# A change to a kernel

A Trainium2 kernel in raw Bass. Each change is traced through the code before it is run; then its result is given, and at the end why.

## The inputs

From the reference program:

~~~python
kernel_name = 'mk_seq_preln_d1_jaxref_r8_2ebc8a'
_drawn_inputs = setup_inputs
def setup_inputs(seed: int=0):
    np.random.seed(seed)
    _w = jnp.asarray
    def _L0_attn_setup():
        import jax, jax.numpy as jnp
        import numpy as np
        HIDDEN = 256
        N_HEADS = 16
        HEAD_DIM = HIDDEN // N_HEADS
        def rotate_half(x):
            x1, x2 = jnp.split(x, 2, axis=-1)
            return jnp.concatenate([-x2, x1], axis=-1)
        key = jax.random.key(seed)
        k0, k1, k2, k3, k4 = jax.random.split(key, 5)
        B, S = (1, 256)
        scale = 1.0 / np.sqrt(HIDDEN)
        return {'hidden_states': jax.random.normal(k0, (B, S, HIDDEN), dtype=jnp.float32), 'Wq': jax.random.normal(k1, (HIDDEN, HIDDEN), dtype=jnp.float32) * scale, 'Wk': jax.random.normal(k2, (HIDDEN, HIDDEN), dtype=jnp.float32) * scale, 'Wv': jax.random.normal(k3, (HIDDEN, HIDDEN), dtype=jnp.float32) * scale, 'Wo': jax.random.normal(k4, (HIDDEN, HIDDEN), dtype=jnp.float32) * scale, 'gate': jnp.zeros((1, N_HEADS, 1, 1), dtype=jnp.float32)}
    _L0_attn_in = _L0_attn_setup()
    def _L0_ffn_setup():
        import jax, jax.numpy as jnp
        import numpy as np
        B, S, D, H = (4, 256, 256, 1024)
        def fwht(x):
            orig_shape = x.shape
            n = orig_shape[-1]
            x = x.reshape(-1, n)
            h = 1
            while h < n:
                xb = x.reshape(-1, n // (2 * h), 2, h)
                a = xb[:, :, 0, :]
                b = xb[:, :, 1, :]
                x = jnp.stack([a + b, a - b], axis=2).reshape(-1, n)
                h *= 2
            scale = jnp.asarray(1.0 / np.sqrt(n), dtype=x.dtype)
            return (x * scale).reshape(orig_shape)
        key = jax.random.key(seed)
        kx, k1, k2, k3 = jax.random.split(key, 4)
        x = jax.random.normal(kx, (B, S, D), dtype=jnp.float32)
        W1 = jax.random.normal(k1, (H, D), dtype=jnp.float32) * (1.0 / np.sqrt(D))
        W2 = jax.random.normal(k2, (D, H), dtype=jnp.float32) * (1.0 / np.sqrt(H))
        W3 = jax.random.normal(k3, (H, D), dtype=jnp.float32) * (1.0 / np.sqrt(D))
        return {'x': x, 'W1': W1, 'W2': W2, 'W3': W3}
    _L0_ffn_in = _L0_ffn_setup()
    _d = {'L0_attn_hidden_states': _L0_attn_in['hidden_states'], 'L0_attn_Wq': _L0_attn_in['Wq'], 'L0_attn_Wk': _L0_attn_in['Wk'], 'L0_attn_Wv': _L0_attn_in['Wv'], 'L0_attn_Wo': _L0_attn_in['Wo'], 'L0_attn_gate': _L0_attn_in['gate'], 'L0_ffn_W1': _L0_ffn_in['W1'], 'L0_ffn_W2': _L0_ffn_in['W2'], 'L0_ffn_W3': _L0_ffn_in['W3']}
    _x0 = _d['L0_attn_hidden_states']
    _d['L0_attn_hidden_states'] = jax.random.normal(jax.random.fold_in(jax.random.key(seed), 1), (4, 256, 256), dtype=_x0.dtype)
    del _x0
    return _d
def setup_inputs(seed=0):
    import zlib
    import numpy as np
    out = dict(_drawn_inputs(seed))
    spreads = {'L0_attn_gate': (0.0, 2.0)}
    factors = {}
    for name, (base, spread) in spreads.items():
        noise = np.random.default_rng([zlib.crc32(name.encode()), seed]).standard_normal(out[name].shape)
        drawn = base * np.exp(spread * noise) if base else spread * noise
        out[name] = jnp.asarray(drawn.astype(out[name].dtype))
    for name, factor in factors.items():
        out[name] = (out[name] * factor).astype(out[name].dtype)
    return out
~~~

## The kernel

This version passes the check below. Parts that the changes do not touch are left out, as marked.

~~~python
from contextlib import ExitStack
import numpy as np
import concourse.bass as bass
from concourse import mybir
F32 = mybir.dt.float32
F32R = mybir.dt.float32r
ALU = mybir.AluOpType
ACT = mybir.ActivationFunctionType
AX = mybir.AxisListType
P = 128
NB, S, D = 4, 256, 256
NH, HD = 16, 16
FF = 1024
TT = S // P
DC = D // P
FC = FF // P
NG = NH // 4
HH = NH // DC
STRIP = 32
VW = HD + 1
MAXROW = 64
EPS = 1e-5
SCALE = HD ** -0.5
C_ID, C_HAD, C_COS, C_SIN, C_MASK = 0, P, 2 * P, 2 * P + S, 2 * P + 2 * S
NCONST = C_MASK + HH
def shape_constants():
# ... lines 27 to 31 left out
    inv_freq = (1.0 / np.float32(10000.0) ** (np.arange(0, D, 2, dtype=np.float32) / np.float32(D))).astype(np.float32)
    inv_freq = inv_freq.reshape(HH, HD).T.reshape(P)
    angle = inv_freq[:, None] * np.arange(S, dtype=np.float32)[None, :]
    c = np.zeros((P, NCONST), np.float32)
    c[:, C_ID:C_ID + P] = np.eye(P)
    c[:, C_HAD:C_HAD + P] = 1 - 2 * parity
    c[:, C_COS:C_COS + S] = np.cos(angle)
# ... lines 39 to 44 stand in the diff
            return ctx.enter_context(nc.sbuf_tensor(name, shape, dt))
        def sem(name):
# ... lines 47 to 56 stand in the diff
        xs = sb("xs", [P, NB, TT, D])
        cst = sb("cst", [P, NCONST])
        ident = cst[:, C_ID:C_ID + P]
        had = cst[:, C_HAD:C_HAD + P]
        cos2 = cst[:, C_COS:C_COS + S].unsqueeze(1).broadcast_to([P, 2, S])
        sin2 = cst[:, C_SIN:C_SIN + S].unsqueeze(1).broadcast_to([P, 2, S])
        mask = cst[:, C_MASK:C_MASK + HH].unsqueeze(2).broadcast_to([P, HH, VW])
        wide_raw = sb("wide_raw", [P, 2, DC, FF])
        narrow_raw = sb("narrow_raw", [P, 2048])
# ... lines 66 to 73 stand in the diff
        w13_hi = sb("w13_hi", [P, 2, DC, FF], F32R)
# ... lines 75 to 81 stand in the diff
        rstd = sb("rstd", [P, TT])
        mhalf = sb("mhalf", [P, TT])
        xn = sb("xn", [P, TT, D])
        hT_hi = sb("hT_hi", [P, DC, S], F32R)
        hT_lo = sb("hT_lo", [P, DC, S], F32R)
        h2T_hi = sb("h2T_hi", [P, DC, S], F32R)
        h2T_lo = sb("h2T_lo", [P, DC, S], F32R)
        prod = sb("prod", [P, 4, 2, S])
        elu = prod[:, 0:2, :, :]
        roped = sb("roped", [P, DC, 2, S])
        part_hi = sb("part_hi", [P, DC, 2, S], F32R)
        part_lo = sb("part_lo", [P, DC, 2, S], F32R)
        feat = sb("feat", [P, DC, 2, S])
        q_stack = sb("q_stack", [P, NH, S], F32R)
# ... lines 96 to 134 stand in the diff
        ROUNDS = range(-1, NB + 1)
        def chunk(b, c):
# ... lines 137 to 146 stand in the diff
            if has(r - 1):
                LN_ORDER.append((2, r - 1))
            if has(r + 2):
                LN_ORDER.append((1, r + 2))
        LN = {key: n for n, key in enumerate(LN_ORDER)}
        def xn_read(n):
            which, b = LN_ORDER[n]
            return (hT_ps if which == 1 else h2T_ps), b + 1
        def butterfly(engine, s):
# ... lines 156 to 160 left out
            src, dst = ((w2_raw, w2_b), (w2_b, w2_raw), (w2_raw, w2_b))[s]
# ... lines 162 to 165 left out
        def _(sp):
# ... lines 167 to 169 left out
            for m, w in enumerate((wqT, wkT)):
                sp.dma_start(wqkv_raw[:, m], w.rearrange("(c p) n -> p c n", p=P)).then_inc(wqkv_in[m], 16)
            sp.dma_start(xs[:, 1], xv(x, 1)).then_inc(x_in[1], 16)
            for m, w in enumerate((w1T, w3T)):
                sp.dma_start(wide_raw[:, m], w.rearrange("(c p) n -> p c n", p=P)).then_inc(w13_in[m], 16)
            sp.wait_ge(wqkv_hi_s, 3)
            sp.wait_ge(wqkv_lo_s, 3)
# ... lines 177 to 191 stand in the diff
                    for m, s in slots:
                        sp.dma_start((q_stack, k_stack)[m][HD * s:HD * s + HD, HH * c:HH * c + HH, :].bitcast(F32),
                                     src[:, c, m, :].bitcast(F32)).then_inc(stack_in[c], 16)
            def load_max(b):
                sp.wait_ge(nm_lo_s, b + 1)
                sp.dma_start(q_stack[MAXROW + 1:MAXROW + 2, :, :].rearrange("o h (t n) -> o (h t) n", t=TT).bitcast(F32),
                             nmT_lo[:].bitcast(F32)).then_inc(maxrow_in, 16)
# ... lines 199 to 213 left out
        def _(act):
# ... lines 215 to 219 left out
            for m in range(3):
                act.wait_ge(wqkv_in[m], 16)
                act.activation(wqkv_hi[:, m], wqkv_raw[:, m], ACT.Copy).then_inc(wqkv_hi_s, 1)
            def evac_hT(b):
                act.wait_ge(hT_ps, b + 1)
                if b >= 1:
                    act.wait_ge(v_ps, b)
                act.activation(hT_hi[:], misc_bank[0][:], ACT.Copy).then_inc(hT_hi_s, 1)
# ... lines 228 to 234 stand in the diff
                if b < 2:
                    act.wait_ge(v_const, 4)
                else:
                    act.wait_ge(pv_group, NG * (b - 1))
                act.activation(v_strips[b % 2][:, :, :, 0:HD],
                               v_bank[b][:].rearrange("p t (h e) -> p t h e", e=HD), ACT.Copy).then_inc(v_sb, 1)
# ... lines 241 to 243 left out
            def evac_kfT(b):
                act.wait_ge(kfT_ps, b + 1)
# ... lines 246 to 258 stand in the diff
                    act.wait_ge(maxrow_in, 32 * b)
                act.activation(nmT_hi[:], pv_bank[0:TT * NH, 0, 0:P], ACT.Copy, scale=-1.0).then_inc(nm_hi_s, 1)
                act.wait_ge(nm_hi_s, b + 1)
                act.dma_start(q_stack[MAXROW:MAXROW + 1, :, :].rearrange("o h (t n) -> o (h t) n", t=TT).bitcast(F32),
                              nmT_hi[:].bitcast(F32)).then_inc(maxrow_in, 16)
            def exp_head(b, h):
                act.wait_ge(exp_ps, NH * b + h + 1)
                if NH * b + h >= 8:
# ... lines 267 to 281 stand in the diff
                    act.wait_ge(up_ps, FC * b)
                act.activation(h2T_hi[:], pv_bank[:], ACT.Copy).then_inc(h2T_hi_s, 1)
            def ffn_tanh(n):
                act.wait_ge(up_ps, n + 1)
                if n == 0:
                    act.wait_ge(w1_lo_s, 1)
# ... lines 288 to 304 left out
            def evac_hadamard(u):
                act.wait_ge(had_ps, u + 1)
                act.activation(w2_raw[:, 2 * u:2 * u + 2, :], exp_bank[u % 2][:], ACT.Copy, scale=1.0 / 64).then_inc(had_sb, 1)
            def split_w2():
                act.wait_ge(fly, 6)
                act.activation(w2_hi[:], w2_b, ACT.Copy).then_inc(w2_hi_s, 1)
            evac_hT(0)
# ... lines 312 to 323 stand in the diff
                if has(r - 2):
                    ffn_tanh(chunk(r - 2, 7))
# ... lines 326 to 333 left out
                if r < 0:
# ... lines 335 to 337 left out
                    evac_kfT(0)
                    evac_hadamard(1)
                    continue
                ffn_step(chunk(r - 1, 0))
                ffn_step(chunk(r - 1, 1))
# ... lines 343 to 351 stand in the diff
                        exp_head(r, h)
                    if h in (2, 6, 12):
                        ffn_step(chunk(r - 1, {2: 4, 6: 5, 12: 6}[h]))
                    if h == 5 and has(r + 1):
# ... lines 356 to 373 stand in the diff
        @block.gpsimd
        def _(pool):
            pool.memset(mhalf[:], -0.5).then_inc(mhalf_set, 1)
            pool.memset(q_stack[:].bitcast(F32), 0.0).then_inc(stack_zero, 1)
# ... lines 378 to 384 left out
            def rope_sums(b, c):
                pool.wait_ge(feat_s, b)
                pool.wait_ge(part_hi_s, DC * b)
                pool.wait_ge(part_lo_s, DC * b)
                pool.wait_ge(rope_prod, 4 * b + 2 * c + 2)
                pool.tensor_tensor(roped[:, c], prod[:, 2 * c], prod[:, 2 * c + 1],
                                   (ALU.subtract, ALU.add)[c]).then_inc(rope_sum, 1)
# ... lines 392 to 398 stand in the diff
                pool.tensor_scalar(elu, roped[:], 0.0, None, ALU.min).then_inc(neg_s, 1)
            def hid_low(n):
# ... lines 401 to 403 left out
                if n >= 3:
# ... lines 405 to 421 stand in the diff
            for r in range(0, NB + 1):
                if has(r + 1):
                    rope_sums(r + 1, 0)
                if has(r - 1):
                    ln_power(LN[(2, r - 1)])
# ... lines 427 to 437 left out
                for c in range(2, FC if r == NB else FC - 1):
# ... lines 439 to 446 stand in the diff
        @block.vector
        def _(dve):
# ... lines 449 to 455 stand in the diff
            def ln_statistics(n):
                which, b = LN_ORDER[n]
                if which == 1:
# ... lines 459 to 465 stand in the diff
                    dve.bn_stats(stats[:, tt, :], src[:, tt, :]).then_inc(ln_stats, 1)
                if n >= 1:
                    dve.wait_ge(ln_xn, TT * n)
                for tt in range(TT):
                    dve.wait_ge(ln_stats, TT * n + tt + 1)
# ... lines 471 to 475 left out
            def ln_normalise(n):
                which, b = LN_ORDER[n]
# ... lines 478 to 491 left out
            def row_maxima(b, heads):
                for h in heads:
                    n = NH * b + h
                    dve.wait_ge(score_ps, n + 1)
                    if h == 0 and b >= 1:
                        dve.wait_ge(maxT_ps, b)
                    dve.tensor_reduce(rowmax[:, h, :], score_bank[h % 2][:], AX.X, ALU.max).then_inc(rowmax_s, 1)
# ... lines 499 to 514 left out
            def first_negative_part():
                dve.wait_ge(rope_sum, DC)
                dve.tensor_scalar(elu, roped[:], 0.0, None, ALU.min).then_inc(neg_s, 1)
# ... lines 518 to 583 stand in the diff
                    dve.wait_ge(maxrow_in, 32 * b)
                dve.scalar_tensor_tensor(out=nmT_lo[:], in0=pv_bank[0:TT * NH, 0, 0:P], scalar=-1.0,
                                         in1=nmT_hi[:].bitcast(F32), op0=ALU.mult, op1=ALU.subtract).then_inc(nm_lo_s, 1)
# ... lines 587 to 629 left out
            row_maxima(0, (0, 1))
            memory_strips(0)
            for r in range(0, NB + 1):
# ... lines 633 to 647 stand in the diff
                    if h == 12:
                        ffn_gate(chunk(r - 1, 0))
                if has(r):
# ... lines 651 to 656 stand in the diff
                    ln_statistics(LN[(1, r + 2)])
# ... lines 658 to 660 left out
                if has(r + 2):
                    ln_normalise(LN[(1, r + 2)])
# ... lines 663 to 670 stand in the diff
                if has(r + 2):
                    low_hT(r + 2)
                ffn_gate(chunk(r - 1, 6))
# ... lines 674 to 685 stand in the diff
        def _(pe):
            free = {}
            def claim(bank):
                if bank.name in free:
                    pe.wait_ge(*free[bank.name])
                return bank
# ... lines 692 to 695 left out
            def transpose_rows(n):
                which, b = LN_ORDER[n]
# ... lines 698 to 702 left out
                for c in range(DC):
                    for tt in range(TT):
                        mm = pe.transpose(bank[:, c, tt * P:tt * P + P], xn[:, tt, c * P:c * P + P], ident)
                mm.then_inc(done, 1)
                free[bank.name] = (reader, b + 1)
            def project_qk(b, part):
# ... lines 709 to 716 left out
                cols = slice(c * P, c * P + P)
                for k in range(DC):
                    mm = three(bank[:, m, :], (wqkv_hi[:, m, k, cols], wqkv_lo[:, m, k, cols]),
# ... lines 720 to 723 left out
            def project_v(b, tt):
# ... lines 725 to 729 left out
                for k in range(DC):
                    mm = three(bank[:, tt, :], (hT_hi[:, k, rows], hT_lo[:, k, rows]),
                               (wqkv_hi[:, 2, k, :], wqkv_lo[:, 2, k, :]), k == 0, k == DC - 1)
                if tt == TT - 1:
                    mm.then_inc(v_ps, 1)
                free[bank.name] = (v_sb, b + 1)
# ... lines 736 to 752 stand in the diff
                    pe.wait_ge(maxrow_in, 32 * (b + 1))
                bank = claim(exp_bank[h % 2])
                for tt in range(TT):
                    mm = pe.matmul(bank[:, tt, :], k_stack[:, h, tt * P:tt * P + P], q_stack[:, h, :],
# ... lines 757 to 777 stand in the diff
                for tt in range(TT):
                    for c in range(DC):
                        mm = pe.transpose(bank[:, tt, c * P:c * P + P], feat[:, c, 1, tt * P:tt * P + P], ident)
                mm.then_inc(kfT_ps, 1)
                free[bank.name] = (kfT_sb, b + 1)
            def memory(b):
                pe.wait_ge(kfT_sb, b + 1)
                pe.wait_ge(v_sb, b + 1)
                bank = claim(misc_bank[0])
                for c in range(DC):
                    for tt in range(TT):
                        mm = pe.matmul(bank[:, c, 0:HH * VW], kfT[:, tt, c * P:c * P + P],
# ... lines 790 to 818 stand in the diff
                    return
                b, c = divmod(n, FC)
                if m == 0 and c == 0:
                    if b == 0:
                        pe.wait_ge(w13_hi_s, 2)
                        pe.wait_ge(w1_lo_s, 1)
# ... lines 825 to 827 left out
                cols = slice(c * P, c * P + P)
# ... lines 829 to 833 left out
                for k in range(DC):
                    mm = pe.matmul(bank[:, m, :], w13_hi[:, m, k, cols], h2T_lo[:, k, :], start=False, stop=(k == DC - 1))
# ... lines 836 to 838 left out
            def ffn_down(n):
# ... lines 840 to 852 left out
                for tt in range(TT):
                    mm = pe.matmul(bank[:, tt, :], hid_lo[:, n % 3, tt * P:tt * P + P], w2_hi[:, c, :],
# ... lines 855 to 857 left out
            def hadamard(u):
# ... lines 859 to 861 left out
                for k in range(2):
                    mm = pe.matmul(bank[:, k, :], had, w2_raw[:, 2 * u + k, :], start=True, stop=True)
# ... lines 864 to 878 left out
            memory(0)
            for r in range(0, NB + 1):
                for h in range(NH):
                    if has(r) and h >= 2:
                        scores(r, (h,))
                    if h < 4 and has(r + 1):
# ... lines 885 to 894 stand in the diff
                        transpose_rows(LN[(2, r - 1)])
# ... lines 896 to 899 left out
                    for i in UP_AT[h]:
# ... lines 901 to 908 stand in the diff
                ffn_down(chunk(r - 1, 1))
                for h in range(NH):
                    if has(r):
                        shifted_scores(r, h)
# ... lines 913 to 920 stand in the diff
                        ffn_down(chunk(r - 1, DOWN_IN_EXP[h]))
                if r == NB:
                    for m in range(2):
                        ffn_up(chunk(r - 1, 7), m)
# ... lines 925 to 937 stand in the diff
           L0_ffn_W1, L0_ffn_W2, L0_ffn_W3):
    import concourse.bacc as bacc
    from concourse.bass_utils import run_bass_kernel_spmd
    def turned(w):
# ... lines 942 to 948 stand in the diff
        "gate": gates,
# ... lines 950 to 958 left out
~~~

## The check

Each version is built for the chip and then run in the instruction-level simulator with its race detector on. The run must end, and the outputs must be finite and agree with the reference within bounds. A version can fail by a data race, a semaphore race, a deadlock, NaN or inf, wrong values, a read of memory that it has not written, or a refusal by the build. The simulator fills memory that was never written with NaN and refuses most reads of bytes that still belong to an earlier tile. The race detector takes semaphore waits and drains, with what follows from them, as order. Queue order serves between TensorE's matmuls and transposes, except in the row-tile case below; on another engine it does not order a compute instruction's write after an earlier compute instruction's read, whatever the distance. It also counts as data races, when nothing orders them, two engines on one PSUM bank and 32-partition quadrant, reads included; two matmuls from different row tiles of one tiling mode into one bank and quadrant; and two Pool instructions in which different Q7 cores both read or both write the same 16 partitions, the cores being counted from each operand's start partition. A wait on an engine's compute instruction covers its earlier compute instructions. Most reads of SBUF or PSUM bytes last written under another tensor's name are refused, padding included.

## Change 1, to the kernel above

~~~diff
--- before.py
+++ after.py
@@ -39,6 +39,11 @@
     c[:, C_SIN:C_SIN + S] = np.sin(angle)
     c[:, C_MASK:C_MASK + HH] = (i[:, None] % HH == np.arange(HH)[None, :])
     return c
+class Bank:
+    def __init__(self, name, ap):
+        self.name, self.ap = name, ap
+    def __getitem__(self, index):
+        return self.ap[index]
 def build(nc, x, wqT, wkT, wvT, woT, gate, w1T, w3T, w2T, const, out):
     with ExitStack() as ctx:
         def sb(name, shape, dt=F32):
@@ -47,10 +52,13 @@
             return ctx.enter_context(nc.semaphore(name))
         def bank(name):
             return ctx.enter_context(nc.psum_tensor(name, [P, 2, 256], F32))
+        def bank_pair(name):
+            return ctx.enter_context(nc.psum_tensor(name, [P, 2, 2, 256], F32))
         score_bank = [bank("score_bank0"), bank("score_bank1")]
         exp_bank = [bank("exp_bank0"), bank("exp_bank1")]
         pv_bank = bank("pv_bank")
-        misc_bank = [bank("misc_bank0"), bank("misc_bank1")]
+        misc_pair = bank_pair("misc_pair")
+        misc_bank = [Bank("misc_bank0", misc_pair[:, 0]), Bank("misc_bank1", misc_pair[:, 1])]
         qk_bank = misc_bank[::-1]
         down_bank = bank("down_bank")
         v_bank = (down_bank,) + (misc_bank[0],) * (NB - 1)
@@ -66,8 +74,6 @@
         wqkv_raw = narrow_raw[:, 0:3 * DC * D].rearrange("p (m c n) -> p m c n", m=3, c=DC)
         w2_raw = narrow_raw[:, :].rearrange("p (c n) -> p c n", c=FC)
         w2_b = wide_raw[:, 1, :, :].rearrange("p c (k n) -> p (c k) n", n=D)
-        den_cols = narrow_raw[:, 0:NG * S]
-        rden = narrow_raw[:, NG * S:]
         ffn_work = [wide_raw[:, 0, 0, 256 * k:256 * k + 256] for k in range(3)]
         wqkv_hi = sb("wqkv_hi", [P, 3, DC, D], F32R)
         wqkv_lo = sb("wqkv_lo", [P, 3, DC, D], F32R)
@@ -75,7 +81,7 @@
         w13_lo = sb("w13_lo", [P, 2, DC, FF], F32R)
         w2_hi = sb("w2_hi", [P, FC, D], F32R)
         w2_lo = sb("w2_lo", [P, FC, D], F32R)
-        wo = sb("wo", [P, NG, D])
+        wo = sb("wo", [P, DC, D])
         stats = sb("stats", [P, TT, 6])
         mv = sb("mv", [P, TT, 2])
         var_eps = sb("var_eps", [P, TT])
@@ -96,39 +102,45 @@
         k_stack = sb("k_stack", [P, NH, S], F32R)
         v_strips = [sb("v_strips0", [P, TT, NH, STRIP]), sb("v_strips1", [P, TT, NH, STRIP])]
         kfT = sb("kfT", [P, TT, D])
-        mem = sb("mem", [P, DC, HH, STRIP])
-        rowmax = sb("rowmax", [P, NH, TT])
+        mem = sb("mem", [P, DC, HH, VW])
+        rowmax_pad = sb("rowmax_pad", [P, P])
+        rowmax = rowmax_pad[:, 0:NH * TT].rearrange("p (h t) -> p h t", t=TT)
         nmT_hi = sb("nmT_hi", [TT * NH, P], F32R)
         nmT_lo = sb("nmT_lo", [TT * NH, P], F32R)
         prob = sb("prob", [P, 8, TT, S])
         att = sb("att", [P, NG, S])
-        lin = wide_raw[:, 0, 1, :].rearrange("p (g n) -> p g n", g=NG)
-        inv = sb("inv", [P, NG, S // STRIP])
-        ginv = sb("ginv", [P, NG, S // STRIP])
-        gcol = sb("gcol", [P, NG])
-        gexp = sb("gexp", [P, NG])
-        gsum = sb("gsum", [P, NG])
-        gate2 = sb("gate2", [P, 2, NG])
+        att_n = sb("att_n", [P, TT, P])
+        lin_n = wide_raw[:, 0, 1, 0:TT * D].rearrange("p (t n) -> p t n", t=TT)
+        comb = wide_raw[:, 0, 1, TT * D:2 * TT * D].rearrange("p (t n) -> p t n", t=TT)
+        combT = sb("combT", [P, DC, S])
+        lin_inv = sb("lin_inv", [P, TT, NH])
+        lin_wt = sb("lin_wt", [P, TT, NH])
+        att_inv = sb("att_inv", [P, TT, HH])
+        att_wt = sb("att_wt", [P, TT, HH])
+        gcol = sb("gcol", [P, NH])
+        gexp = sb("gexp", [P, NH])
+        gsum = sb("gsum", [P, NH])
+        gate2 = sb("gate2", [P, 2, NH])
         hid_hi = sb("hid_hi", [P, 3, S], F32R)
         hid_lo = sb("hid_lo", [P, 3, S], F32R)
         x_in = [sem(f"x_in{b}") for b in range(NB)]
         wqkv_in = [sem(f"w{m}_in") for m in "qkv"]
         w13_in = [sem("w1_in"), sem("w3_in")]
-        (const_in, w2_in, wo_in, gate_in, mhalf_set, wo_zero, stack_zero, k_zero, v_const, mem_zero, wqkv_hi_s, wqkv_lo_s, w13_hi_s, w1_lo_s, w3_lo_s,
+        (const_in, w2_in, wo_in, gate_in, pad_zero, mhalf_set, stack_zero, k_zero, v_const, wqkv_hi_s, wqkv_lo_s, w13_hi_s, w1_lo_s, w3_lo_s,
          had_ps, had_sb, fly, w2_hi_s, w2_lo_s, gate_exp, gate_s) = [sem(n) for n in (
-             "const_in w2_in wo_in gate_in mhalf_set wo_zero stack_zero k_zero v_const mem_zero wqkv_hi_s wqkv_lo_s w13_hi_s w1_lo_s w3_lo_s "
+             "const_in w2_in wo_in gate_in pad_zero mhalf_set stack_zero k_zero v_const wqkv_hi_s wqkv_lo_s w13_hi_s w1_lo_s w3_lo_s "
              "had_ps had_sb fly w2_hi_s w2_lo_s gate_exp gate_s").split()]
         (ln_stats, ln_mv, ln_ve, ln_rstd, ln_xn, hT_ps, hT_hi_s, hT_lo_s, h2T_ps, h2T_hi_s, h2T_lo_s) = [
             sem(n) for n in ("ln_stats ln_mv ln_ve ln_rstd ln_xn hT_ps hT_hi_s hT_lo_s h2T_ps h2T_hi_s h2T_lo_s").split()]
         (qk_ps, v_ps, v_sb, rope_prod, rope_sum, part_hi_s, part_lo_s, neg_s, elu_s, feat_s, kfT_ps,
-         kfT_sb, mem_ps, mem_sb, lin_ps, lin_sb) = [sem(n) for n in (
+         kfT_sb, mem_ps, mem_sb, lin_ps) = [sem(n) for n in (
              "qk_ps v_ps v_sb rope_prod rope_sum part_hi_s part_lo_s neg_s elu_s feat_s kfT_ps "
-             "kfT_sb mem_ps mem_sb lin_ps lin_sb").split()]
+             "kfT_sb mem_ps mem_sb lin_ps").split()]
         stack_in = [sem("stack_in0"), sem("stack_in1")]
-        (score_ps, rowmax_s, maxT_ps, nm_hi_s, nm_lo_s, maxrow_in, exp_ps, prob_s, pv_group, att_sb, dencol_s,
-         inv_s, ginv_s, rden_s, norm_att, norm_lin, comb_s, wo_ps, x2_s) = [sem(n) for n in (
-             "score_ps rowmax_s maxT_ps nm_hi_s nm_lo_s maxrow_in exp_ps prob_s pv_group att_sb dencol_s "
-             "inv_s ginv_s rden_s norm_att norm_lin comb_s wo_ps x2_s").split()]
+        (score_ps, rowmax_s, maxT_ps, nm_hi_s, nm_lo_s, maxrow_in, exp_ps, prob_s, pv_group, att_sb, lin_inv_s, lin_wt_s, lin_n_s,
+         attT_ps, att_inv_s, att_wt_s, att_n_s, comb_s, combT_ps, combT_sb, wo_ps, x2_s) = [sem(n) for n in (
+             "score_ps rowmax_s maxT_ps nm_hi_s nm_lo_s maxrow_in exp_ps prob_s pv_group att_sb lin_inv_s lin_wt_s lin_n_s "
+             "attT_ps att_inv_s att_wt_s att_n_s comb_s combT_ps combT_sb wo_ps x2_s").split()]
         (up_ps, tanh_s, gated_s, hid_s, hid_hi_s, hid_lo_s, down_ps, y_s, y_out) = [sem(n) for n in (
             "up_ps tanh_s gated_s hid_s hid_hi_s hid_lo_s down_ps y_s y_out").split()]
         block = ctx.enter_context(nc.Block())
@@ -137,10 +149,12 @@
             return FC * b + c if 0 <= b < NB else None
         def chunk_bank(n):
             return (exp_bank if n % FC in (7, 0, 1, 2) else score_bank)[n % 2]
+        def stack_count(b):
+            return 16 * (6 + 7 * b)
         def has(b):
             return 0 <= b < NB
-        PIECES = (slice(0, 2), slice(2, 3), slice(3, 4))
-        NP = len(PIECES)
+        def lin_view():
+            return misc_pair[:].rearrange("p t c n -> p (t c) n")[:, :, 0:HH * VW].rearrange("p a (h e) -> p a h e", e=VW)
         LN_ORDER = []
         LN_ORDER.append((1, 0))
         for r in ROUNDS:
@@ -177,15 +191,14 @@
             sp.dma_start(w2_raw, w2T.rearrange("(c p) n -> p c n", p=P)).then_inc(w2_in, 16)
             for b in range(2, NB):
                 sp.dma_start(xs[:, b], xv(x, b)).then_inc(x_in[b], 16)
-            sp.wait_ge(wo_zero, 1)
-            for j in range(4):
-                sp.dma_start(wo[STRIP * j:STRIP * j + HD, :, :],
-                             woT.rearrange("(g j e) n -> j e g n", j=4, e=HD)[j]).then_inc(wo_in, 16)
+            sp.dma_start(wo[:], woT.rearrange("(c p) n -> p c n", p=P)).then_inc(wo_in, 16)
             def load_stacks(b, c):
                 if b == 0:
                     sp.wait_ge(stack_zero, 2)
                 else:
                     sp.wait_ge(exp_ps, NH * (b - 1) + HH * (c + 1))
+                    sp.dma_start(q_stack[MAXROW:MAXROW + 2, HH * c:HH * c + HH, :].bitcast(F32),
+                                 k_stack[MAXROW + 2:MAXROW + 4, HH * c:HH * c + HH, :].bitcast(F32)).then_inc(stack_in[c], 16)
                 for src, ready, slots in ((part_hi, part_hi_s, ((0, 0), (0, 2), (1, 0), (1, 1))),
                                           (part_lo, part_lo_s, ((0, 1), (1, 2)))):
                     sp.wait_ge(ready, DC * b + c + 1)
@@ -228,7 +241,7 @@
             def split_parts(b, c):
                 act.wait_ge(rope_sum, DC * b + c + 1)
                 if b >= 1:
-                    act.wait_ge(stack_in[c], 96 * b)
+                    act.wait_ge(stack_in[c], stack_count(b - 1))
                 act.activation(part_hi[:, c], roped[:, c], ACT.Copy).then_inc(part_hi_s, 1)
             def evac_v(b):
                 act.wait_ge(v_ps, b + 1)
@@ -246,13 +259,6 @@
                 if b >= 1:
                     act.wait_ge(mem_ps, b)
                 act.activation(kfT[:], misc_bank[0][:], ACT.Copy).then_inc(kfT_sb, 1)
-            def evac_lin(b, u):
-                act.wait_ge(lin_ps, 2 * b + u + 1)
-                if b == 0:
-                    act.wait_ge(w1_lo_s, 1)
-                else:
-                    act.wait_ge(comb_s, NP * b)
-                act.activation(lin[:, 2 * u:2 * u + 2, :], misc_bank[u][:], ACT.Copy).then_inc(lin_sb, 1)
             def split_max(b):
                 act.wait_ge(maxT_ps, b + 1)
                 if b >= 1:
@@ -267,15 +273,15 @@
                     act.wait_ge(pv_group, (NH * b + h - 8) // 4 + 1)
                 act.activation(prob[:, h % 8], exp_bank[h % 2][:], ACT.Exp, scale=SCALE).then_inc(prob_s, 1)
             def evac_att(b, u):
-                gs = PIECES[u]
-                act.wait_ge(pv_group, NG * b + gs.stop)
+                act.wait_ge(pv_group, NG * b + 2 * u + 2)
+                if b >= 1:
+                    act.wait_ge(attT_ps, 2 * (b - 1) + u + 1)
+                act.activation(att[:, 2 * u:2 * u + 2, :], pv_bank[:], ACT.Copy).then_inc(att_sb, 1)
+            def evac_combT(b, u):
+                act.wait_ge(combT_ps, 2 * b + u + 1)
                 if b >= 1:
                     act.wait_ge(wo_ps, b)
-                src = (pv_bank[:], pv_bank[:, 0:1], misc_bank[1][:, 0:1])[u]
-                act.activation(att[:, gs, :], src, ACT.Copy).then_inc(att_sb, 1)
-            def evac_x2(b):
-                act.wait_ge(ln_stats, TT * (LN[(2, b)] + 1))
-                act.activation(xs[:, b], pv_bank[:], ACT.Copy).then_inc(x2_s, 1)
+                act.activation(combT[:, u, :], pv_bank[:, 0, :], ACT.Copy).then_inc(combT_sb, 1)
             def evac_h2T(b):
                 act.wait_ge(h2T_ps, b + 1)
                 if b >= 1:
@@ -312,12 +318,12 @@
             for m in range(2):
                 split_wide(m)
             for r in ROUNDS:
-                if has(r - 1):
-                    evac_x2(r - 1)
                 if r < 0:
                     evac_v(0)
                 if has(r + 1):
                     split_parts(r + 1, 0)
+                if has(r - 1):
+                    evac_combT(r - 1, 1)
                 if r == 0:
                     evac_hadamard(2)
                     evac_hadamard(3)
@@ -343,9 +349,6 @@
                 if has(r):
                     split_max(r)
                 ffn_step(chunk(r - 1, 2))
-                if has(r):
-                    evac_lin(r, 0)
-                    evac_lin(r, 1)
                 ffn_step(chunk(r - 1, 3))
                 for h in range(NH):
                     if has(r):
@@ -356,18 +359,18 @@
                         exp_elu(r + 1)
                     if h == 8 and has(r + 2):
                         evac_hT(r + 2)
-                    if h == 11 and has(r):
+                    if h == 10 and has(r):
                         evac_att(r, 0)
+                    if h == 14 and has(r):
+                        evac_combT(r, 0)
                     if h == 15 and has(r - 1):
                         if r == NB:
                             ffn_tanh(chunk(r - 1, 7))
                         split_hid(chunk(r - 1, 6))
+                if has(r + 1):
+                    evac_kfT(r + 1)
                 if has(r):
                     evac_att(r, 1)
-                if has(r + 1):
-                    evac_kfT(r + 1)
-                if has(r):
-                    evac_att(r, 2)
                 if r == 0:
                     split_w2()
             split_hid(chunk(NB - 1, 7))
@@ -392,7 +395,7 @@
             def low_parts(b):
                 for c in range(DC):
                     pool.wait_ge(part_hi_s, DC * b + c + 1)
-                    pool.wait_ge(stack_in[c], 96 * b)
+                    pool.wait_ge(stack_in[c], stack_count(b - 1))
                     pool.tensor_tensor(part_lo[:, c], roped[:, c], part_hi[:, c].bitcast(F32), ALU.subtract).then_inc(part_lo_s, 1)
             def negative_part(b):
                 pool.wait_ge(rope_sum, DC * (b + 1))
@@ -405,17 +408,12 @@
                     pool.wait_ge(down_ps, n - 2)
                 pool.tensor_tensor(hid_lo[:, n % 3, :], ffn_work[n % 3], hid_hi[:, n % 3, :].bitcast(F32),
                                    ALU.subtract).then_inc(hid_lo_s, 1)
-            def norm_linear(b):
-                pool.wait_ge(rden_s, (NP + 1) * b + 1)
-                v = lin.rearrange("p g n -> p (g n)")
-                pool.tensor_tensor(v, v, rden, ALU.mult).then_inc(norm_lin, 1)
             ln_power(0)
             pool.memset(k_stack[:].bitcast(F32), 0.0).then_inc(k_zero, 1)
             pool.wait_ge(k_zero, 1)
             pool.memset(k_stack[MAXROW:MAXROW + 2].bitcast(F32), 1.0).then_inc(stack_zero, 1)
             pool.wait_ge(stack_zero, 2)
             ln_power(1)
-            pool.memset(wo[:], 0.0).then_inc(wo_zero, 1)
             for m, done in enumerate((w1_lo_s, w3_lo_s)):
                 pool.wait_ge(w13_hi_s, m + 1)
                 pool.tensor_tensor(w13_lo[:, m], wide_raw[:, m], w13_hi[:, m].bitcast(F32), ALU.subtract).then_inc(done, 1)
@@ -439,8 +437,6 @@
                     hid_low(chunk(r - 1, c))
                     if c == 3 and has(r + 2):
                         ln_power(LN[(1, r + 2)])
-                    if c == 4 and has(r):
-                        norm_linear(r)
                 if r == 0:
                     pool.wait_ge(w2_hi_s, 1)
                     pool.tensor_tensor(w2_lo[:], w2_b, w2_hi[:].bitcast(F32), ALU.subtract).then_inc(w2_lo_s, 1)
@@ -449,7 +445,7 @@
             def zeros_and_ones():
                 for k in range(2):
                     dve.memset(v_strips[k][:], 0.0).then_inc(v_const, 1)
-                dve.memset(mem[:], 0.0).then_inc(mem_zero, 1)
+                dve.memset(rowmax_pad[:, NH * TT:], 0.0).then_inc(pad_zero, 1)
                 dve.wait_ge(v_const, 2)
                 for k in range(2):
                     dve.memset(v_strips[k][:, :, :, HD:VW], 1.0).then_inc(v_const, 1)
@@ -459,7 +455,9 @@
                     dve.wait_ge(x_in[b], 16)
                 else:
                     dve.wait_ge(wo_ps, b + 1)
-                src = xs[:, b] if which == 1 else pv_bank
+                    dve.tensor_tensor(xs[:, b], xs[:, b], pv_bank[:], ALU.add).then_inc(x2_s, 1)
+                    dve.wait_ge(x2_s, b + 1)
+                src = xs[:, b]
                 if n >= 1:
                     dve.wait_ge(ln_mv, TT * n)
                 for tt in range(TT):
@@ -518,66 +516,62 @@
             def features(b):
                 dve.wait_ge(elu_s, b + 1)
                 if b >= 1:
-                    dve.wait_ge(lin_ps, 2 * b)
+                    dve.wait_ge(lin_ps, b)
                 dve.scalar_tensor_tensor(out=feat[:].rearrange("p c m n -> p (c m n)"),
                                          in0=roped[:].rearrange("p c m n -> p (c m n)"), scalar=1.0,
                                          in1=elu.rearrange("p c m n -> p (c m n)"),
                                          op0=ALU.add, op1=ALU.max).then_inc(feat_s, 1)
             def memory_strips(b):
                 dve.wait_ge(mem_ps, b + 1)
-                if b == 0:
-                    dve.wait_ge(mem_zero, 1)
-                else:
-                    dve.wait_ge(lin_ps, 2 * b)
+                if b >= 1:
+                    dve.wait_ge(lin_ps, b)
                 for c in range(DC):
-                    dve.tensor_tensor(mem[:, c, :, 0:VW],
+                    dve.tensor_tensor(mem[:, c],
                                       misc_bank[0][:, c, 0:HH * VW].rearrange("p (h e) -> p h e", e=VW),
                                       mask, ALU.mult).then_inc(mem_sb, 1)
-            def weights(b, use):
-                n = (NP + 1) * b + use
-                groups = slice(0, NG) if use == 0 else PIECES[use - 1]
-                cols = slice(groups.start * S, groups.stop * S)
-                blocks = den_cols[:, cols].rearrange("p (k n) -> p k n", n=STRIP)
-                if use == 0:
-                    dve.wait_ge(lin_sb, 2 * (b + 1))
-                    src = lin
-                    if b == 0:
-                        dve.wait_ge(gate_s, 3)
-                        dve.wait_ge(fly, 6)
-                        dve.wait_ge(had_ps, 4)
-                    else:
-                        dve.wait_ge(ginv_s, n)
-                        dve.wait_ge(norm_att, NP * b)
+            def linear_part(b):
+                dve.wait_ge(lin_ps, b + 1)
+                if b == 0:
+                    dve.wait_ge(gate_s, 3)
+                    dve.wait_ge(w1_lo_s, 1)
                 else:
-                    dve.wait_ge(att_sb, NP * b + use)
-                    src = att[:, groups, :]
-                    dve.wait_ge(inv_s, n)
-                dve.transpose(den_cols[:, cols], src.rearrange("p g n -> p (g n)")).then_inc(dencol_s, 1)
-                dve.wait_ge(dencol_s, n + 1)
+                    dve.wait_ge(lin_wt_s, b)
+                src = lin_view()
+                dve.reciprocal(lin_inv[:].rearrange("p t (c h) -> p (t c) h", h=HH), src[:, :, :, HD]).then_inc(lin_inv_s, 1)
+                dve.wait_ge(lin_inv_s, b + 1)
+                if b >= 1:
+                    dve.wait_ge(lin_n_s, b)
+                dve.tensor_tensor(lin_wt[:], lin_inv[:], gate2[:, 1, :].unsqueeze(1).broadcast_to([P, TT, NH]), ALU.mult).then_inc(lin_wt_s, 1)
+                dve.wait_ge(lin_wt_s, b + 1)
+                if b >= 1:
+                    dve.wait_ge(comb_s, 2 * b)
+                dve.tensor_tensor(lin_n[:].rearrange("p t (c h e) -> p (t c) h e", h=HH, e=HD), src[:, :, :, 0:HD],
+                                  lin_wt[:].rearrange("p t (c h) -> p (t c) h", h=HH).unsqueeze(3).broadcast_to([P, TT * DC, HH, HD]),
+                                  ALU.mult).then_inc(lin_n_s, 1)
+            def combine(b, u):
+                n = 2 * b + u
+                strips = pv_bank[:].rearrange("p t (s e) -> p (t s) e", e=STRIP)
+                dve.wait_ge(attT_ps, n + 1)
                 if n >= 1:
-                    dve.wait_ge(ginv_s, n)
-                dve.reciprocal(inv[:, groups].rearrange("p g k -> p (g k)"), blocks[:, :, HD]).then_inc(inv_s, 1)
-                dve.wait_ge(inv_s, n + 1)
+                    dve.wait_ge(att_wt_s, n)
+                dve.reciprocal(att_inv[:].rearrange("p t h -> p (t h)"), strips[:, :, HD]).then_inc(att_inv_s, 1)
+                dve.wait_ge(att_inv_s, n + 1)
                 if n >= 1:
-                    dve.wait_ge(rden_s, n)
-                gw = gate2[:, 1 if use == 0 else 0, groups]
-                width = [P, groups.stop - groups.start, S // STRIP]
-                dve.tensor_tensor(ginv[:, groups], inv[:, groups], gw.unsqueeze(2).broadcast_to(width), ALU.mult).then_inc(ginv_s, 1)
-                dve.wait_ge(ginv_s, n + 1)
-                if use > 0:
-                    dve.wait_ge(norm_lin, b + 1)
-                full = [P, width[1] * width[2], STRIP]
-                dve.transpose(rden[:, cols].rearrange("p (k n) -> p k n", n=STRIP),
-                              ginv[:, groups].rearrange("p g k -> p (g k)").unsqueeze(2).broadcast_to(full)).then_inc(rden_s, 1)
-            def combine(b, u):
-                weights(b, u + 1)
-                dve.wait_ge(rden_s, (NP + 1) * b + u + 2)
-                gs = PIECES[u]
-                piece = att[:, gs, :].rearrange("p g n -> p (g n)")
-                dve.tensor_tensor(piece, piece, rden[:, gs.start * S:gs.stop * S], ALU.mult).then_inc(norm_att, 1)
-                dve.wait_ge(norm_att, NP * b + u + 1)
-                dve.wait_ge(norm_lin, b + 1)
-                dve.tensor_tensor(piece, piece, lin[:, gs, :].rearrange("p g n -> p (g n)"), ALU.add).then_inc(comb_s, 1)
+                    dve.wait_ge(att_n_s, n)
+                dve.tensor_tensor(att_wt[:], att_inv[:], gate2[:, 0, HH * u:HH * u + HH].unsqueeze(1).broadcast_to([P, TT, HH]),
+                                  ALU.mult).then_inc(att_wt_s, 1)
+                dve.wait_ge(att_wt_s, n + 1)
+                if n >= 1:
+                    dve.wait_ge(comb_s, n)
+                dve.tensor_tensor(att_n[:].rearrange("p t (h e) -> p (t h) e", e=HD), strips[:, :, 0:HD],
+                                  att_wt[:].rearrange("p t h -> p (t h)").unsqueeze(2).broadcast_to([P, TT * HH, HD]),
+                                  ALU.mult).then_inc(att_n_s, 1)
+                dve.wait_ge(att_n_s, n + 1)
+                dve.wait_ge(lin_n_s, b + 1)
+                if b >= 1:
+                    dve.wait_ge(combT_ps, n - 1)
+                cols = slice(u * P, u * P + P)
+                dve.tensor_tensor(comb[:, :, cols], att_n[:], lin_n[:, :, cols], ALU.add).then_inc(comb_s, 1)
             def low_max(b):
                 dve.wait_ge(nm_hi_s, b + 1)
                 if b >= 1:
@@ -633,15 +627,13 @@
                 for h in range(NH):
                     if has(r) and h >= 2:
                         row_maxima(r, (h,))
-                    if h == 2 and has(r - 1):
-                        combine(r - 1, 2)
                     if 3 <= h < 7 and has(r + 1):
                         rope_product(r + 1, h - 3)
                     if h == 4 and has(r - 1):
                         ln_statistics(LN[(2, r - 1)])
                     if h == 7:
                         ffn_gate(chunk(r - 2, 7))
-                    if h == 5 and has(r - 1):
+                    if h == 6 and has(r - 1):
                         ln_normalise(LN[(2, r - 1)])
                     if h == 9 and has(r - 1):
                         low_h2T(r - 1)
@@ -651,6 +643,8 @@
                     low_max(r)
                 ffn_gate(chunk(r - 1, 1))
                 ffn_gate(chunk(r - 1, 2))
+                if has(r):
+                    linear_part(r)
                 if has(r - 2):
                     second_residual(r - 2)
                 if has(r + 2):
@@ -663,8 +657,6 @@
                 if r == 0:
                     butterfly(dve, 2)
                 ffn_gate(chunk(r - 1, 4))
-                if has(r):
-                    weights(r, 0)
                 if has(r + 1):
                     features(r + 1)
                 ffn_gate(chunk(r - 1, 5))
@@ -674,12 +666,10 @@
                 if has(r):
                     combine(r, 0)
                 if has(r + 1):
-                    row_maxima(r + 1, (0,))
+                    row_maxima(r + 1, (0, 1))
+                    memory_strips(r + 1)
                 if has(r):
                     combine(r, 1)
-                if has(r + 1):
-                    row_maxima(r + 1, (1,))
-                    memory_strips(r + 1)
             ffn_gate(chunk(NB - 1, 7))
             second_residual(NB - 1)
         @block.tensor
@@ -736,17 +726,19 @@
             def scores(b, heads):
                 for h in heads:
                     if h % HH == 0:
-                        pe.wait_ge(stack_in[h // HH], 96 * (b + 1))
+                        pe.wait_ge(stack_in[h // HH], stack_count(b))
                     bank = claim(score_bank[h % 2])
                     for tt in range(TT):
-                        mm = pe.matmul(bank[:, tt, :], q_stack[0:MAXROW, h, tt * P:tt * P + P], k_stack[0:MAXROW, h, :],
+                        mm = pe.matmul(bank[:, tt, :], q_stack[:, h, tt * P:tt * P + P], k_stack[:, h, :],
                                        start=True, stop=True)
                     mm.then_inc(score_ps, 1)
                     free[bank.name] = (rowmax_s, NH * b + h + 1)
             def transpose_max(b):
                 pe.wait_ge(rowmax_s, NH * (b + 1))
+                if b == 0:
+                    pe.wait_ge(pad_zero, 1)
                 bank = claim(pv_bank)
-                pe.transpose(bank[0:TT * NH, 0, 0:P], rowmax[:].rearrange("p h t -> p (h t)"), ident).then_inc(maxT_ps, 1)
+                pe.transpose(bank[:, 0, 0:P], rowmax_pad[:], ident).then_inc(maxT_ps, 1)
                 free[bank.name] = (nm_lo_s, b + 1)
             def shifted_scores(b, h):
                 if h == 0:
@@ -757,21 +749,33 @@
                                    start=True, stop=True)
                 mm.then_inc(exp_ps, 1)
                 free[bank.name] = (prob_s, NH * b + h + 1)
-            def product_v(b, g, tt):
-                if g == 0 and tt == 0:
+            def product_v(b, g):
+                if g == 0:
                     pe.wait_ge(v_sb, b + 1)
-                bank, half = (pv_bank, g % 2) if g < 3 else (misc_bank[1], 0)
-                if tt == 0:
-                    pe.wait_ge(prob_s, NH * b + 4 * g + 4)
-                    if g != 1:
-                        claim(bank)
-                for j in range(4):
-                    h = 4 * g + j
-                    mm = pe.matmul(bank[STRIP * j:STRIP * j + STRIP, half, :], v_strips[b % 2][:, tt, h, :],
-                                   prob[:, h % 8, tt, :], start=(tt == 0), stop=(tt == TT - 1))
-                if tt == TT - 1:
-                    mm.then_inc(pv_group, 1)
-                free[bank.name] = (att_sb, NP * b + (1, 1, 2, 3)[g])
+                pe.wait_ge(prob_s, NH * b + 4 * g + 4)
+                bank = claim(pv_bank) if g % 2 == 0 else pv_bank
+                for tt in range(TT):
+                    for j in range(4):
+                        h = 4 * g + j
+                        mm = pe.matmul(bank[STRIP * j:STRIP * j + STRIP, g % 2, :], v_strips[b % 2][:, tt, h, :],
+                                       prob[:, h % 8, tt, :], start=(tt == 0), stop=(tt == TT - 1))
+                mm.then_inc(pv_group, 1)
+                free[bank.name] = (att_sb, 2 * b + g // 2 + 1)
+            def transpose_att(b, u):
+                pe.wait_ge(att_sb, 2 * b + u + 1)
+                bank = claim(pv_bank)
+                for tt in range(TT):
+                    for g in range(2):
+                        mm = pe.transpose(bank[:, tt, g * P:g * P + P], att[:, 2 * u + g, tt * P:tt * P + P], ident)
+                mm.then_inc(attT_ps, 1)
+                free[bank.name] = (att_n_s, 2 * b + u + 1)
+            def transpose_comb(b, u):
+                pe.wait_ge(comb_s, 2 * b + u + 1)
+                bank = claim(pv_bank)
+                for tt in range(TT):
+                    mm = pe.transpose(bank[:, 0, tt * P:tt * P + P], comb[:, tt, u * P:u * P + P], ident)
+                mm.then_inc(combT_ps, 1)
+                free[bank.name] = (combT_sb, 2 * b + u + 1)
             def transpose_features(b):
                 pe.wait_ge(feat_s, b + 1)
                 bank = claim(misc_bank[0])
@@ -790,29 +794,26 @@
                                        v_strips[b % 2][:, tt, HH * c:HH * c + HH, 0:VW],
                                        start=(tt == 0), stop=(tt == TT - 1))
                 mm.then_inc(mem_ps, 1)
-                free[bank.name] = (mem_sb, 2 * (b + 1))
-            def read_memory(b, c):
-                pe.wait_ge(mem_sb, 2 * (b + 1))
-                bank = claim(misc_bank[c])
-                for u in range(2):
-                    mm = pe.matmul(bank[:, u, :], mem[:, c, 4 * u:4 * u + 4, :].rearrange("p h e -> p (h e)"),
-                                   feat[:, c, 0, :], start=True, stop=True)
+                free[bank.name] = (mem_sb, DC * (b + 1))
+            def read_memory(b):
+                pe.wait_ge(mem_sb, DC * (b + 1))
+                for tt in range(TT):
+                    bank = claim(misc_bank[tt])
+                    for c in range(DC):
+                        mm = pe.matmul(bank[:, c, 0:HH * VW], feat[:, c, 0, tt * P:tt * P + P],
+                                       mem[:, c].rearrange("p h e -> p (h e)"), start=True, stop=True)
+                    free[bank.name] = (lin_n_s, b + 1)
                 mm.then_inc(lin_ps, 1)
-                free[bank.name] = (lin_sb, 2 * b + c + 1)
-            def residual_in(b):
+            def project_out(b):
+                if b == 0:
+                    pe.wait_ge(wo_in, 16)
+                pe.wait_ge(combT_sb, 2 * (b + 1))
                 bank = claim(pv_bank)
                 for tt in range(TT):
-                    pe.matmul(bank[:, tt, :], ident, xs[:, b, tt, :], start=(tt == 0), stop=False, skip_group_check=True)
-            def project_out(b, g):
-                if g == 0 and b == 0:
-                    pe.wait_ge(wo_in, 64)
-                pe.wait_ge(comb_s, NP * b + (1, 1, 2, 3)[g])
-                bank = pv_bank
-                for tt in range(TT):
-                    mm = pe.matmul(bank[:, tt, :], att[:, g, tt * P:tt * P + P], wo[:, g, :],
-                                   start=False, stop=(g == NG - 1), skip_group_check=True)
-                if g == NG - 1:
-                    mm.then_inc(wo_ps, 1)
+                    for c in range(DC):
+                        mm = pe.matmul(bank[:, tt, :], combT[:, c, tt * P:tt * P + P], wo[:, c, :],
+                                       start=(c == 0), stop=(c == DC - 1))
+                mm.then_inc(wo_ps, 1)
                 free[bank.name] = (x2_s, b + 1)
             def ffn_up(n, m):
                 if n is None:
@@ -885,10 +886,10 @@
                         project_qk(r + 1, h)
                     if h in (6, 7) and r == 0:
                         hadamard(h - 4)
-                    if h == 0 and has(r - 1):
-                        residual_in(r - 1)
-                    if 1 <= h < 5 and has(r - 1):
-                        project_out(r - 1, h - 1)
+                    if h == 1 and has(r - 1):
+                        transpose_comb(r - 1, 1)
+                    if h == 3 and has(r - 1):
+                        project_out(r - 1)
                     if h in (9, 10) and has(r + 1):
                         project_v(r + 1, h - 9)
                     if h == 8 and has(r - 1):
@@ -901,8 +902,7 @@
                         ffn_up(chunk(r - 1, i // 2), i % 2)
                 if has(r):
                     transpose_max(r)
-                    read_memory(r, 0)
-                    read_memory(r, 1)
+                    read_memory(r)
                 for m in range(2):
                     ffn_up(chunk(r - 1, 3), m)
                 ffn_down(chunk(r - 1, 0))
@@ -913,8 +913,12 @@
                     if h in UP_IN_EXP:
                         c, m = UP_IN_EXP[h]
                         ffn_up(chunk(r - 1, c), m)
-                    if has(r) and h >= 5 and h % 4 in (1, 2):
-                        product_v(r, h // 4 - 1, h % 4 - 1)
+                    if has(r) and h in (5, 9):
+                        product_v(r, h // 4 - 1)
+                    if has(r) and h == 11:
+                        transpose_att(r, 0)
+                    if has(r) and h == 14:
+                        transpose_comb(r, 0)
                     if h == 7 and has(r + 2):
                         transpose_rows(LN[(1, r + 2)])
                     if h in DOWN_IN_EXP:
@@ -925,13 +929,14 @@
                 if has(r + 1):
                     transpose_features(r + 1)
                 ffn_down(chunk(r - 1, 5))
+                if has(r):
+                    product_v(r, 2)
+                    product_v(r, 3)
                 if has(r + 1):
                     scores(r + 1, (0, 1))
+                    memory(r + 1)
                 if has(r):
-                    for tt in range(TT):
-                        product_v(r, NG - 1, tt)
-                if has(r + 1):
-                    memory(r + 1)
+                    transpose_att(r, 1)
                 ffn_down(chunk(r - 1, 6))
             ffn_down(chunk(NB - 1, 7))
 def kernel(L0_attn_hidden_states, L0_attn_Wq, L0_attn_Wk, L0_attn_Wv, L0_attn_Wo, L0_attn_gate,
@@ -942,7 +947,7 @@
         return np.ascontiguousarray(np.asarray(w).T)
     def by_dim(w):
         return np.ascontiguousarray(np.asarray(w).T.reshape(D, DC, HH, HD).transpose(0, 1, 3, 2).reshape(D, D))
-    gates = np.ascontiguousarray(np.repeat(np.asarray(L0_attn_gate).reshape(NG, 4).T, STRIP, axis=0))
+    gates = np.ascontiguousarray(np.broadcast_to(np.asarray(L0_attn_gate).reshape(1, NH), (P, NH)))
     arrays = {
         "x": np.ascontiguousarray(L0_attn_hidden_states),
         "wqT": by_dim(L0_attn_Wq), "wkT": by_dim(L0_attn_Wk), "wvT": turned(L0_attn_Wv), "woT": turned(L0_attn_Wo),
~~~

### Trace

1. Hunks in order.
   - `Bank` wrapper and `misc_pair`, a two-bank PSUM tensor, replace two `misc_bank` tensors.
   - `den_cols` and `rden` go; `wo` becomes [P, DC, D]; `mem` is packed to VW; `rowmax_pad` is [P, P].
   - New names are `att_n`, `lin_n`, `comb`, `combT`, `lin_inv/wt` and `att_inv/wt`. Gate tensors take NH columns, and semaphores are renamed.
   - `stack_count(b)` and `lin_view` are new; SP loads `wo` in one DMA and adds a DMA that zeroes the q_stack max rows.
   - ACT: `evac_lin` and `evac_x2` go, `evac_combT` arrives, `evac_att` takes two groups.
   - Pool: `norm_linear` and the `wo` memset go.
   - DVE: `linear_part`, a new `combine`, the residual add in `ln_statistics`, and a new call order.
   - PE: full-height `scores` and `transpose_max`, `product_v`, `transpose_att`, `transpose_comb`, `read_memory`, `project_out`, and new placements.
   - Host: `gates` becomes [P, NH].

2. PSUM: 2 score + 2 exp + pv + 2 misc + down = 8 banks, exactly the 8 that exist. `lin_view` reads both misc banks in one VectorE operand, and the Trainium skill's advanced-details page says one instruction may read several banks. Each `tensor_tensor` in `linear_part` has one PSUM input and three free dims (4, 8, 16). Shapes match: `lin_wt` viewed as [P, 4, 8] is broadcast over 16.

3. Does `scores` over all 128 rows pick up stale maxima? Rows 64 and 65 of `k_stack` are 1.0, so the same rows of `q_stack` must be zero. For batch 0 the memset gives that. For b >= 1 the new DMA copies `k_stack[66:68]`, which is zero, after `exp_ps >= NH*(b-1)+HH*(c+1)`, so after the readers of the old maxima. Counts: b=0 brings 6*16 = 96 = `stack_count(0)`; b=1 adds 7*16, giving 208 = 16*13. The next max-row DMA follows `nm_hi_s` or `nm_lo_s`, hence all `scores(b)`. Stale rows are excluded.

4. Can `low_parts(b)` wait on `stack_count(-1)`? The Pool prologue goes from `ln_power(0)` through the w13 splits straight to the round loop and makes no such call. The visible `rope_sums` call of the round uses `r + 1`, and `first_negative_part` on DVE serves batch 0. Nothing printed shows a Pool call with b=0.

5. `transpose_max` reads 128 columns: 32 come from `row_maxima`, 96 from the memset behind `pad_zero`. Both are waited for at b=0.

6. `linear_part`: W1's raw bytes under `lin_n` are released by `w1_lo_s >= 1`. `lin_inv`, `lin_wt` and `lin_n` each wait for the last reader (`lin_wt_s`, `lin_n_s`, `comb_s 2b`). PE reclaims the misc banks on `lin_n_s b+1`. `mem` is written whole and waits for `lin_ps b`. No unordered pair appears.

7. `product_v`: for g=0, quadrants j=0..3 get `start` at tt=0 and accumulate at tt=1. g=1 clears bits in the same quadrants only after half 0 has finished, so nothing is lost. `evac_att(b,0)` waits for `pv_group 4b+2`, and `transpose_att` for `att_sb`.

8. The residual add into `xs[:, b]` waits for `wo_ps b+1`. PE got there after transposing `xn`, so the earlier `xs` reads of LN 1 are complete. `x2_s` is waited for before `bn_stats`.

9. Can PE pass the second output half? Take r=1 (`has(0)` and `has(2)` both true). PE code order: h=1 `transpose_comb(0, 1)`, h=3 `scores(1, (3,))`, `project_qk(2, 3)`, then `project_out(0)`, and only at h=4 `scores(1, (4,))`. `project_out(0)` waits with `pe.wait_ge(combT_sb, 2 * (b + 1))`, that is `combT_sb >= 2`. Increment 1 came from `evac_combT(0,0)` in round 0; increment 2 can only come from `evac_combT(0, 1)`.

10. ACT in round 1 issues, in order, `split_parts(r + 1, 0)` and then `evac_combT(r - 1, 1)`. `split_parts(2, 0)` begins with `act.wait_ge(rope_sum, DC * b + c + 1)`, which is `rope_sum >= 5`. Batches 0 and 1 give 4, so the fifth is Pool's `rope_sums(2, 0)`. That waits for `pool.wait_ge(rope_prod, 4 * b + 2 * c + 2)`, which is `rope_prod >= 10`. Its operands are `prod[:, 0]` and `prod[:, 1]`.

11. Which DVE instructions supply 9 and 10? `if 3 <= h < 7 and has(r + 1): rope_product(r + 1, h - 3)`: product 0 at h=3, product 1 at h=4. The body of `rope_product` is left out, but the thresholds 4b+2 and 4b+4 with four calls a batch fix one increment per product. At h=4 DVE first issues `row_maxima(r, (h,))`, which waits for `score_ps >= NH*1+5 = 21`. The 21st increment comes from `scores(1, (4,))`, which PE issues after `project_out(0)`.

12. Is there another way round the ring? `scores(1, (0,1))` ran in round 0 and h=2, 3 before `project_out`, so `score_ps` stands at 20. No other call produces head 4, and no other engine writes `combT`. Queue position is fixed on each engine, since a wait blocks what follows. The ring is PE `project_out(0)` -> ACT `evac_combT(0,1)` behind `split_parts(2,0)` -> Pool `rope_sums(2,0)` -> DVE `rope_product(2,1)` behind `row_maxima(1,(4,))` -> PE `scores(1,(4,))` behind `project_out(0)`. It closes on itself.

13. Did the old order have the ring? Its ACT also waited early, in `evac_x2`, for `ln_stats`. But the old `project_out` waited on `comb_s`, which DVE raised by h=2, so PE went on to `scores` 4. The new dependence of PE on ACT behind `split_parts` is what binds.

14. Does round 0 stop first? There `has(-1)` is false, so `project_out` is not called. `transpose_comb(0, 0)` at h=14 needs `combine(0, 0)`, itself behind `features(1)` and `low_hT(2)`, whose ACT sources sit at h=5 and h=8. Round 0 is passable on the printed lines.

15. Weighing: layouts, bank counts, zeroed rows and buffer reuse hold up where printed. The four-engine ring in round 1 depends on no timing and is certain on every schedule. The expected result is a hang before any second-residual output, with no earlier fault found.

Verdict before the run: it deadlocks (chance of passing: 4 in 100).

### Result

The version deadlocked.

~~~text
DeadlockException: Deadlock detected!
simulate(): machine quiescent with 7 timeline(s) still parked — deadlock:
  Core 0: PE waits for ACT, ACT waits for PL, PL waits for DVE, DVE waits for PE.
  Core 0: PE is stuck at I-1969 (EventSemaphore, just before kernel.py:814): combT_sb (Sem177) is 1 and must be >= 2. ACT I-281 (Activation, kernel.py:284) would add 1, but comes 2 instructions after I-278, where ACT is stuck; 6 more instructions would add to it.
  Core 0: ACT is stuck at I-278 (EventSemaphore, just before kernel.py:245): rope_sum (Sem145) is 4 and must be >= 5. PL I-781 (TensorTensor, kernel.py:393) would add 1, but PL is stuck at it; 3 more instructions would add to it.
  Core 0: PL is stuck at I-781 (TensorTensor, kernel.py:393): rope_prod (Sem144) is 9 and must be >= 10. DVE I-1128 (TensorTensor, kernel.py:505) would add 1, but comes 2 instructions after I-1124, where DVE is stuck; 6 more instructions would add to it.
  Core 0: DVE is stuck at I-1124 (TensorReduce, kernel.py:496): score_ps (Sem158) is 20 and must be >= 21. PE I-1976 (Matmult, kernel.py:732) would add 1, but comes 6 instructions after I-1969, where PE is stuck; 43 more instructions would add to it.
  Core 0: SP is stuck at I-105 (DMACopy, kernel.py:210): nm_lo_s (Sem162) is 1 and must be >= 2. DVE I-1186 (TensorScalarPtr, kernel.py:579) would add 1, but comes 34 instructions after I-1124, where DVE is stuck; 2 more instructions would add to it.
~~~

## Why change 1 failed

Another version passed the same check. Against the failing version:

~~~diff
--- before.py
+++ after.py
@@ -318,12 +318,12 @@
             for m in range(2):
                 split_wide(m)
             for r in ROUNDS:
+                if has(r - 1):
+                    evac_combT(r - 1, 1)
                 if r < 0:
                     evac_v(0)
                 if has(r + 1):
                     split_parts(r + 1, 0)
-                if has(r - 1):
-                    evac_combT(r - 1, 1)
                 if r == 0:
                     evac_hadamard(2)
                     evac_hadamard(3)
~~~

In round 1, ACT reaches `split_parts(r + 1, 0)` before `evac_combT(r - 1, 1)`.

- ACT is parked on `act.wait_ge(rope_sum, DC * b + c + 1)`: for b=2, c=0 it needs 5 and has 4.
- The fifth increment is Pool's `rope_sums(2, 0)`, which needs `rope_prod >= 10` and sees 9.
- The tenth is DVE's `rope_product(2, 1)` at h=4, behind `row_maxima(1, (4,))`, which needs `score_ps >= 21` and sees 20.
- The 21st comes from `scores(1, (4,))`, which PE issues after `project_out(0)`.
- `project_out(0)` waits for `combT_sb >= 2` and sees 1. The missing increment is `evac_combT(0, 1)`, still queued behind `split_parts(2, 0)`.

The repair moves `if has(r - 1): evac_combT(r - 1, 1)` to the top of the round. That call needs only `combT_ps >= 2`, from PE's `transpose_comb(0, 1)` at h=1, and `comb_s >= 2`, from round 0's `combine(0, 1)`. Neither needs a batch 2 rope product, so the ring is cut; this is a cure.

The rule is in the code and message: a wait holds everything behind it on its engine. The cycle does not depend on timing. The skill's hang guide names an unsatisfiable set of semaphore waits as a cause of kernel hangs, so a chip would hang too (not run).

The trace in hindsight. The forecast was right. Steps 9 to 12 decided it, and the message repeats their ring and their counts: `combT_sb` 1 of 2, `rope_sum` 4 of 5, `rope_prod` 9 of 10, `score_ps` 20 of 21.

Step 2 is false in "Each `tensor_tensor` in `linear_part` has one PSUM input": the one that writes `lin_wt` reads `lin_inv` and `gate2`, both SBUF, so it has none. Its operands also have two free dims (2, 16), not the three that the step gives to each. The limit of one PSUM input is still kept.

Step 11 inferred one increment per product because the body of `rope_product` is left out; the value 9 bears that out. The value 1 of `combT_sb` settles step 14: round 0 got through its own `evac_combT(0, 0)`.

To carry over. When a change makes one engine wait for a copy made by another, list what stands ahead of that copy in the second engine's program, and follow each of those waits back to see whether it needs something the first engine issues only after its own wait.
